# A change to a kernel

A Trainium2 kernel in raw Bass. Each change is traced through the code before it is run; then its result is given, and at the end why.

## The inputs

From the reference program:

~~~python
kernel_name = 'mk_macaron_d2_jaxref_r8_7d0402'
~~~

The reference program's inputs, by name, type and shape:

~~~text
L0_attn_x: float32 [8, 256, 128]
L0_attn_ln_scale: float32 [128]
L0_attn_ln_bias: float32 [128]
L0_attn_W_hidden: float32 [128, 512]
L0_attn_b_hidden: float32 [512]
L0_attn_W_qk: float32 [128, 128]
L0_attn_b_qk: float32 [128]
L0_attn_os_weight: float32 [2, 128]
L0_attn_os_bias: float32 [2, 128]
L0_attn_W_out: float32 [256, 128]
L0_attn_b_out: float32 [128]
L0_ffn_norm_scale: float32 [128]
L0_ffn_w_router: float32 [8, 128]
L0_ffn_w_up: float32 [8, 512, 128]
L0_ffn_w_down: float32 [8, 128, 256]
L1_attn_wq: float32 [128, 64]
L1_attn_bq: float32 [64]
L1_attn_wk: float32 [128, 64]
L1_attn_bk: float32 [64]
L1_attn_wv: float32 [128, 128]
L1_attn_bv: float32 [128]
L1_attn_wo: float32 [128, 128]
L1_attn_bo: float32 [128]
L1_ffn_norm_scale: float32 [128]
L1_ffn_w_router: float32 [8, 128]
L1_ffn_w_up: float32 [8, 704, 128]
L1_ffn_w_down: float32 [8, 128, 352]
~~~

## The kernel

This version passes the check below. Parts that the changes do not touch are left out, as marked.

~~~python
import concourse.bass as bass
from concourse import mybir
from contextlib import ExitStack
F32 = mybir.dt.float32
F32R = mybir.dt.float32r
BF16 = mybir.dt.bfloat16
I32 = mybir.dt.int32
ALU = mybir.AluOpType
ACT = mybir.ActivationFunctionType
AX = mybir.AxisListType
P = 128
NT = 512
TB = NT // P
NB = 4
E = 8
SEQ = 256
HID = 256
# ... lines 18 to 24 left out
BIAS = 2 * HID + 2 * P
HUGE = 3.0e38
GROUPS = [[0], [1], [2], [3]]
NG = len(GROUPS)
GROUP_OF = [g for b in range(NB) for g in range(NG) if b in GROUPS[g]]
TILES = [(2 * NT * len(g) + E * (P - 1)) // P for g in GROUPS]
CH = [TB * len(g) for g in GROUPS]
STEPS = sum(TILES)
START = [[s * STEPS + sum(TILES[:g]) for g in range(NG)] for s in range(4)]
# ... lines 34 to 71 stand in the diff
        if ROUND_AT[r_] == t_:
# ... lines 73 to 80 stand in the diff
    UP_TURN += [(n_, "both")] if LAYER[s_] == 0 else [(n_, "gate"), (n_, "up")]
UP_BANK = {turn: q for q, turn in enumerate(UP_TURN)}
class Links:
    def __init__(self, eng, sem):
        self.eng, self.sem, self.n = eng, sem, 0
    def __call__(self, ins):
        self.n += 1
        ins.then_inc(self.sem, 1)
        self.eng.wait_ge(self.sem, self.n)
def after(eng, sem, count):
    if count > 0:
        eng.wait_ge(sem, count)
def macaron(nc, x, up0, down0, up1, down1a, down1b, router, norm, att0_w, att0_qk, att0_out, att0_cols,
            att1_w, att1_out, bias_rows, out):
    ctx = ExitStack()
    with ctx:
        def sb(name, cols, dt=F32, rows=P):
            return ctx.enter_context(nc.sbuf_tensor(name, [rows, cols], dt))
        def sem(name):
            return ctx.enter_context(nc.semaphore(name))
        def bank(name):
            return ctx.enter_context(nc.psum_tensor(name, [P, NT], F32))
        upW = [sb(f"up{i}", 2 * HIDDEN[1] + PAD) for i in range(RING)]
# ... lines 104 to 110 stand in the diff
        xgT = [sb(f"rows_T{i}", NT) for i in range(3)]
        hid = [sb(f"hidden{i}", 3 * P) for i in range(4)]
        ysb = [sb(f"y_tile{i}", NT) for i in range(4)]
        gath = [sb(f"y_rows{i}", 2 * NT) for i in range(2)]
# ... lines 115 to 117 left out
        spare = sb("spare", 2)
        a_st = sb("a_stats", TB * 6)
        a_mv = sb("a_meanvar", TB * 2)
        a_ve = sb("a_var", TB)
        a_rs = sb("a_rstd", TB)
# ... lines 123 to 126 left out
        b_st = sb("b_stats", TB * 6)
        b_mv = sb("b_meanvar", TB * 2)
        b_ve = sb("b_var", 2 * TB)
        b_rs = sb("b_rstd", 2 * TB)
# ... lines 131 to 142 left out
        w1 = [sb(f"w_first{b}", TB) for b in range(NB)]
        w2 = [sb(f"w_second{b}", TB) for b in range(NB)]
# ... lines 145 to 150 left out
        base = sb("base", E)
# ... lines 152 to 157 left out
        eid = [sb(f"expert{g}", TILES[g], I32) for g in range(NG)]
        ident = sb("ident", P)
        ones = sb("ones", P)
        tri = sb("tri", P)
        before_me = sb("before_me", P)
# ... lines 163 to 175 stand in the diff
        w_hid = sb("a0_hidden", 2 * HID)
        w_qk = sb("a0_qk", P)
# ... lines 178 to 183 left out
        S = [bank(f"side{i}") for i in range(3)]
        xg_d = [nc.dram_tensor(f"rows_dram{g}", [TILES[g] * P, P], F32, kind="Internal").ap() for g in range(NG)]
        y_d = [nc.dram_tensor(f"y_dram{g}", [TILES[g] * P, P], F32, kind="Internal").ap() for g in range(NG)]
        x_loaded = [sem(f"x_loaded{b}") for b in range(NB)]
        norm_loaded = sem("norm_loaded")
        small_loaded = sem("small_loaded")
        up_loaded = [sem(f"up_loaded{i}") for i in range(RING)]
        bias_loaded = sem("bias_loaded")
        down_loaded = sem("down_loaded")
        down1_loaded = sem("down1_loaded")
        zero_stored = [sem(f"zero_stored{g}") for g in range(NG)]
# ... lines 195 to 210 stand in the diff
        av_ready, og_ready, ao_ready = sem("av_ready"), sem("og_ready"), sem("ao_ready")
        qkv_ready, min_ready, v_ready, exp_ready = sem("qkv_ready"), sem("min_ready"), sem("v_ready"), sem("exp_ready")
        phi_ready, kv_ready, kcum_ready, den_used = sem("phi_ready"), sem("kv_ready"), sem("kcum_ready"), sem("den_used")
        cum_ready, cum_used = sem("cum_ready"), sem("cum_used")
        att_ready, attT_ready, attT_used = sem("att_ready"), sem("attT_ready"), sem("attT_used")
        z_ready, skip_done = sem("z_ready"), sem("skip_done")
        zT_ready, score_ready, d_ready, th_ready = sem("zT_ready"), sem("score_ready"), sem("d_ready"), sem("th_ready")
        chosen_ready, rank_ready, pos_ready, eid_ready = sem("chosen_ready"), sem("rank_ready"), sem("pos_ready"), sem("eid_ready")
        dve_link = sem("dve_link")
        def xs(t, b, at=0, n=NT):
            return t[:, b * NT + at:b * NT + at + n]
# ... lines 222 to 225 left out
        def last_of(b):
            return b == GROUPS[GROUP_OF[b]][-1]
# ... lines 228 to 231 left out
        def _(sp):
            def load_x(b):
                sp.dma_start(tiles(xs(X, b)), x[b * NT:(b + 1) * NT, :].rearrange("(t p) d -> p t d", p=P)).then_inc(x_loaded[b], 16)
            def store_zeros(g):
                view = xg_d[g].rearrange("(p t) d -> p t d", p=P)
                for a in range(0, TILES[g], 4):
                    n = min(4, TILES[g] - a)
                    sp.dma_start(view[:, a:a + n, :], tiles(zeros[:, 0:n * P])).then_inc(zero_stored[g], 16)
            load_x(0)
            sp.dma_start(wn[:, :], norm).then_inc(norm_loaded, 16)
            sp.dma_start(wr[:, :], router).then_inc(norm_loaded, 16)
            sp.wait_ge(zeros_ready, 1)
            store_zeros(0)
            load_x(1)
            sp.dma_start(dn0[:, :], down0).then_inc(down_loaded, 16)
            load_x(2)
            load_x(3)
            sp.dma_start(stage[:, :], bias_rows).then_inc(bias_loaded, 16)
            for dst, src in ((w_hid, att0_w), (w_qk, att0_qk), (w_o0, att0_out), (cols0, att0_cols), (w_qkv, att1_w), (w_o1, att1_out)):
                sp.dma_start(dst[:, :], src).then_inc(small_loaded, 16)
            for g in range(1, NG):
                store_zeros(g)
            def load_rows(r):
                s, g, a, n = ROUNDS[r]
                sp.wait_ge(scattered[g], 16 * 2 * CH[g] * (s + 1))
                if r >= 4:
                    sp.wait_ge(s2_free, S2_TURN["rows", r - 4])
                sp.dma_start(tiles(xg[r % 4][:, 0:n * P]), xg_d[g][a * P:(a + n) * P, :].rearrange("(t p) d -> p t d", p=P)).then_inc(rows_loaded[r % 4], 16)
            def load_up(n):
# ... lines 261 to 264 left out
                if a == 0:
                    sp.wait_ge(eid_ready, gidx(s, g))
                if n >= RING:
                    sp.wait_ge(gate_done, n - RING + 1)
                    after(sp, up_done, n - RING + 1 - 2 * STEPS)
                v = sp.value_load(eid[g][0:1, a:a + 1], min_val=0, max_val=E - 1)
                sp.dma_start(upW[n % RING][:, 0:w], (up0, up1)[l][:, bass.ds(v * w, w)]).then_inc(up_loaded[n % RING], 16)
            def slot(t):
                if 0 <= t + AHEAD < SLOTS:
                    load_up(t + AHEAD)
                for r in range(len(ROUNDS)):
                    if END_ROUND[r] + STORE - 1 == t:
                        s, g, a, n = ROUNDS[r]
                        sp.wait_ge(y_done, r + 1)
                        sp.dma_start(y_d[g][a * P:(a + n) * P, :].rearrange("(t p) d -> p t d", p=P), tiles(ysb[r % 4][:, 0:n * P])).then_inc(y_stored[r % 4], 16)
                for r in range(len(ROUNDS)):
                    if LOAD_AT[r] == t:
                        load_rows(r)
                if t == 32:
# ... lines 284 to 291 stand in the diff
            sp.wait_ge(out_stored, 16 * NB)
        @block.gpsimd
        def _(pool):
# ... lines 295 to 297 left out
            last.then_inc(consts, 1)
            pool.memset(ident[:, :], 0.0).then_inc(const_base, 1)
# ... lines 300 to 305 stand in the diff
                pool.memset(tiles(prio[:, :], E)[:, :, e:e + 1], float(E - e))
            for j in range(max(TILES)):
                pool.memset(tile_no[:, j * E:(j + 1) * E], float(j))
            for j in range(JT):
                pool.memset(tiles(tile_rows[:, :], JT)[:, :, j:j + 1], float(j * P))
# ... lines 311 to 331 stand in the diff
                        if s1 == 0:
                            pool.wait_ge(zero_stored[g], 16 * ((TILES[g] + 3) // 4))
                    for at in (2 * c, 2 * c + 1):
                        pool.indirect_dma_start(out=xg_d[g], out_offset=bass.IndirectOffsetOnAxis(ap=pos[g][:, at:at + 1], axis=0),
                                                in_=xs(Z, GROUPS[g][c // TB], c % TB * P, P), in_offset=None,
                                                bounds_check=TILES[g] * P - 1, oob_is_err=False).then_inc(scattered[g], 16)
            def gather(s, b, o):
                g = GROUP_OF[b]
                c = o - GATHER
                if 0 <= c < TB:
                    if c == 0:
                        for r in range(len(ROUNDS)):
                            if ROUNDS[r][0:2] == (s, g):
                                pool.wait_ge(y_stored[r % 4], 16 * (r // 4 + 1))
                        after(pool, combined, NB * s + b - 1)
                    i = TB * GROUPS[g].index(b) + c
                    for k2 in range(2):
# ... lines 349 to 355 stand in the diff
                    if t == 0:
                        pool.wait_ge(phi_ready, ka)
# ... lines 358 to 361 left out
                    pool.tensor_tensor(R[3 + t].rearrange("p (h f g) -> p h f g", f=F, g=G),
                                       kk.unsqueeze(3).to_broadcast([P, HEADS, F, G]),
                                       vv.unsqueeze(2).to_broadcast([P, HEADS, F, G]), ALU.mult).then_inc(kv_ready, 1)
            def slot(t):
                for s, b, o in chains(t):
                    if s in (0, 2):
# ... lines 368 to 374 stand in the diff
                slot(t)
        @block.scalar
        def _(act):
            def store_zeros(g):
                per = TILES[g] * P // P
# ... lines 380 to 383 left out
            def store_y(r):
# ... lines 385 to 388 left out
                act.activation(ysb[r % 4][:, 0:n * P], Y[r % 2][:, 0:n * P], ACT.Copy).then_inc(y_done, 1)
# ... lines 390 to 395 left out
            def rows(r):
                s, g, a, n = ROUNDS[r]
                act.wait_ge(rows_T, r + 1)
                act.activation(xgT[r % 3][:, 0:n * P], S[2][:, 0:n * P], ACT.Copy, scale=wn[:, LAYER[s]:LAYER[s] + 1]).then_inc(s2_free, 1)
# ... lines 400 to 409 stand in the diff
                    else:
                        act.activation(th[:, :], lg[:, :], ACT.Tanh, scale=0.5).then_inc(th_ready, 1)
            def attention(l, j, ka):
                if j == 7:
                    act.wait_ge(ynT_ready, ka + 4 * l)
                    if l == 0:
                        act.activation(xT[:, :], S[1][:, :], ACT.Identity, scale=cols0[:, 0:1], bias=cols0[:, 1:2]).then_inc(xT_ready, 1)
                    else:
                        act.activation(xT[:, :], S[1][:, :], ACT.Copy).then_inc(xT_ready, 1)
                if l == 0:
# ... lines 420 to 424 left out
                    if j in (11, 12):
                        q = j - 11
                        act.wait_ge(sim_ready, 2 * ka - 1 + q)
                        act.activation(R[6 + q], S[1 - q][:, :], ACT.Relu, scale=1.0 / SEQ).then_inc(relu_ready, 1)
                else:
                    if j in (10, 13):
# ... lines 431 to 435 left out
                        act.activation(tiles(R[1][:, q * SEQ:(q + 1) * SEQ]), tiles(S[q][:, :], 2 * P)[:, :, P:2 * P], ACT.Copy).then_inc(v_ready, 1)
# ... lines 437 to 440 left out
                    if j == 20:
                        act.wait_ge(attT_ready, ka)
                        act.activation(R[1], S[1][:, :], ACT.Copy).then_inc(attT_used, 1)
            def slot(t):
# ... lines 445 to 449 left out
                for r in range(len(ROUNDS)):
                    if ROUND_AT[r] == t:
                        rows(r)
                for s, b, o in chains(t):
                    if s in (0, 2):
# ... lines 455 to 467 stand in the diff
        @block.vector
        def _(dve):
            link = Links(dve, dve_link)
            def mult(n):
# ... lines 472 to 480 left out
                dve.tensor_tensor(h, u, h, ALU.mult).then_inc(mult_done, 1)
            def stats(b, st):
# ... lines 483 to 529 stand in the diff
                g = GROUP_OF[b]
                c0 = TB * GROUPS[g].index(b)
# ... lines 532 to 554 stand in the diff
                    link(dve.tensor_reduce(m1[:, :], v(sc), AX.X, ALU.max))
# ... lines 556 to 568 stand in the diff
                    if l == 0:
                        dve.tensor_tensor(lg[:, 0:TB], m1[:, :], m2[:, :], ALU.subtract).then_inc(d_ready, 1)
# ... lines 571 to 582 stand in the diff
                    total = S[2][:, n * E:(n + 1) * E]
                    many = tiles(over_tile[:, :], JT)
                    link(dve.tensor_tensor(many, over(total, JT), tiles(tile_rows[:, :], JT), ALU.is_gt))
                    link(dve.tensor_reduce(n_tiles[:, :], many, AX.X, ALU.add))
                    link(dve.tensor_tensor_scan(end_tile[:, :], ones[:, 0:E], n_tiles[:, :], 0.0, ALU.mult, ALU.add))
                    link(dve.tensor_tensor(base[:, :], end_tile[:, :], n_tiles[:, :], ALU.subtract))
                    first_row = base[:, :].unsqueeze(1).to_broadcast([P, n, E])
                    ro = tiles(row_of[:, 0:n * E], E)
                    dve.scalar_tensor_tensor(ro, first_row, float(P), tiles(S[2][:, 0:n * E], E), ALU.mult, ALU.add).then_inc(s2_free, 1)
                    dve.wait_ge(s2_free, S2_TURN["rank", s1, b])
                    both = row_pick[:, 0:n * 2 * E].rearrange("p (c k e) -> p c k e", k=2, e=E)
                    link(dve.tensor_tensor(both, picked, ro.unsqueeze(2).to_broadcast([P, n, 2, E]), ALU.mult))
                    link(dve.tensor_reduce(pos_f[:, 0:2 * n], tiles(row_pick[:, 0:n * 2 * E], E), AX.X, ALU.add))
                    dve.tensor_copy(pos[g][:, :], pos_f[:, 0:2 * n]).then_inc(pos_ready, 1)
                    ended = tiles(is_end[0:1, 0:t * E], E)
                    link(dve.tensor_tensor(ended, end_tile[0:1, :].unsqueeze(1).to_broadcast([1, t, E]), tiles(tile_no[0:1, 0:t * E], E), ALU.is_le))
                    link(dve.tensor_reduce(eid_f[0:1, 0:t], ended, AX.X, ALU.add))
                    dve.tensor_scalar(eid[g][0:1, :], eid_f[0:1, 0:t], float(E - 1), None, ALU.min).then_inc(eid_ready, 1)
            def weights(l, b, k):
# ... lines 602 to 605 left out
                else:
                    link(dve.tensor_scalar(thn[:, :], th[:, :], -1.0, 1.0, ALU.mult, ALU.add))
                    link(dve.reciprocal(thn[:, :], thn[:, :]))
                    link(dve.scalar_tensor_tensor(lg[:, :], th[:, :], 1.0, thn[:, :], ALU.add, ALU.mult))
                    link(dve.tensor_reduce(wsum[:, :], tiles(lg[:, 0:TB * E], E), AX.X, ALU.add))
                    link(dve.reciprocal(wsum[:, :], wsum[:, :]))
# ... lines 612 to 621 stand in the diff
                        dve.wait_ge(proj_used, 5 * ka - 4)
                        link(dve.tensor_scalar(R[1], R[0], cols0[:, 5:6], cols0[:, 7:8], ALU.mult, ALU.add))
                        dve.tensor_scalar(R[0], R[0], cols0[:, 6:7], cols0[:, 8:9], ALU.mult, ALU.add).then_inc(qk_ready, 1)
                    if j in (11, 12):
                        q = j - 11
                        dve.wait_ge(relu_ready, 2 * ka - 1 + q)
                        dve.tensor_tensor(R[6 + q], R[6 + q], R[6 + q], ALU.mult).then_inc(sq_ready, 1)
                    if j in (13, 14):
                        q = j - 13
                        dve.wait_ge(av_ready, 2 * ka - 1 + q)
                        gate = tiles(region[:, 2 * NT:4 * NT], NT)[:, :, q * SEQ:(q + 1) * SEQ]
# ... lines 633 to 639 stand in the diff
                        dve.wait_ge(qkv_ready, 2 * ka - 1 + q)
                        dve.tensor_scalar(tiles(R[2][:, q * SEQ:(q + 1) * SEQ]), tiles(S[q][:, :], 2 * P)[:, :, 0:P], 0.0, None,
# ... lines 642 to 648 left out
                    if j == 15:
                        dve.wait_ge(kcum_ready, ka)
                        dve.tensor_tensor(tiles(kden[:, :], 64), tiles(S[0][:, 0:TB * 64], 64), tiles(R[0])[:, :, 0:64], ALU.mult).then_inc(den_used, 1)
# ... lines 652 to 655 left out
                    if j in (16, 17, 18, 19):
# ... lines 657 to 659 left out
                        dve.tensor_tensor(R[2].rearrange("p (h f g) -> p h f g", f=F, g=G),
                                          S[(t + 1) % 2][:, :].rearrange("p (h f g) -> p h f g", f=F, g=G),
                                          qq.unsqueeze(3).to_broadcast([P, HEADS, F, G]), ALU.mult).then_inc(cum_used, 1)
                        dve.wait_ge(cum_used, 4 * ka - 3 + t)
                        link(dve.tensor_reduce(xT[:, t * P:(t + 1) * P].rearrange("p (h g) -> p h g", g=G),
                                               R[2].rearrange("p (h f g) -> p h g f", f=F, g=G), AX.X, ALU.add))
                    if j == 19:
                        o = xT[:, :].rearrange("p (a g) -> p a g", g=G)
# ... lines 668 to 680 stand in the diff
                    if s in (0, 2):
# ... lines 682 to 693 stand in the diff
        @block.tensor
        def _(pe):
# ... lines 696 to 723 left out
            def up(n):
# ... lines 725 to 731 left out
                if a % 4 == 0:
                    pe.wait_ge(s2_free, S2_TURN["rows", r])
# ... lines 734 to 754 left out
            def rows(r):
                s, g, a, n = ROUNDS[r]
                pe.wait_ge(rows_loaded[r % 4], 16 * (r // 4 + 1))
                claim("rows", r)
                for c in range(n):
                    last = pe.transpose(S[2][:, c * P:(c + 1) * P], xg[r % 4][:, c * P:(c + 1) * P], ident[:, :])
                last.then_inc(rows_T, 1)
            def route(s1, b, o):
# ... lines 763 to 780 stand in the diff
                    pe.matmul(S[2][:, 0:(n + 1) * E], before_b[:, :], chosen[g][:, :], start=True, stop=False)
                    for c in range(n):
                        col = chosen[g][:, c * E:(c + 1) * E].unsqueeze(1).to_broadcast([P, n - c, E])
                        last = pe.matmul(tiles(S[2][:, (c + 1) * E:(n + 1) * E], E), ones_b[:, :], col, start=False, stop=(c == n - 1))
                    last.then_inc(rank_ready, 1)
            def attention(l, j, ka):
                if j == 7:
                    if l == 0 and ka == 1:
                        pe.wait_ge(small_loaded, 16 * 6)
                        pe.wait_ge(bias_split, 1)
# ... lines 791 to 794 left out
                if l == 0:
                    if j == 8:
                        pe.wait_ge(xT_ready, ka)
                        pe.matmul(S[0][:, :], w_qk[:, :], xT[:, :], start=True, stop=True).then_inc(proj_ready, 1)
                    if j in (8, 9):
# ... lines 800 to 802 left out
                        pe.matmul(S[1 - c][:, :], w_hid[:, HID + c * P:HID + (c + 1) * P], xT[:, :], start=True, stop=True).then_inc(proj_ready, 1)
                    if j in (9, 10):
                        q = j - 9
                        pe.wait_ge(proj_used, 5 * ka - 3 + q)
# ... lines 807 to 813 stand in the diff
                        pe.wait_ge(proj_used, 5 * ka - 1 + q)
                        pe.wait_ge(qk_ready, ka)
                        for t in range(2):
                            last = pe.matmul(S[1 - q][:, t * SEQ:(t + 1) * SEQ], R[0][:, q * SEQ + t * P:q * SEQ + (t + 1) * P],
# ... lines 818 to 827 left out
                    if j == 15:
                        pe.wait_ge(og_ready, 2 * ka)
                        for t in range(TB):
# ... lines 831 to 837 stand in the diff
                        q = j - 8
                        pe.wait_ge(xT_ready, NB + ka)
# ... lines 840 to 846 stand in the diff
                        for t in range(TB):
                            o = S[0][:, t * 64:(t + 1) * 64]
                            last = pe.matmul(o, tri[:, :], R[0][:, t * P + 64:(t + 1) * P], start=True, stop=(t % 2 == 0))
                            if t % 2:
                                last = pe.matmul(o, ones[:, :], R[0][:, (t - 1) * P + 64:t * P], start=False, stop=True)
# ... lines 852 to 866 left out
                    if j == 20:
                        pe.wait_ge(att_ready, ka)
                        for t in range(TB):
                            last = pe.transpose(S[1][:, t * P:(t + 1) * P], xT[:, t * P:(t + 1) * P], ident[:, :])
                        last.then_inc(attT_ready, 1)
                    if j == 21:
                        pe.wait_ge(attT_used, ka)
# ... lines 874 to 880 stand in the diff
                    up(t)
                if 0 <= t - DOWN < SLOTS:
                    down(t - DOWN)
                for r in range(len(ROUNDS)):
                    if ROUND_AT[r] == t:
                        rows(r)
                for s, b, o in chains(t):
                    if s in (0, 2):
# ... lines 889 to 896 stand in the diff
                slot(t)
_OUTS = [((8, 256, 128), "float32")]
def kernel(**inputs):
# ... lines 900 to 906 left out
    def down(w, first, rows, chunks):
        part = w[:, :, first:first + rows * chunks]
        e, d, _ = part.shape
# ... lines 910 to 913 left out
    arrays = {
# ... lines 915 to 926 left out
                          osw[0], osw[1], osb[0], osb[1]),
# ... lines 928 to 934 stand in the diff
    for name, a in arrays.items():
        a = np.ascontiguousarray(a)
        feed[f"in_{name}"] = a
        args.append(nc.dram_tensor(f"in_{name}", a.shape, mybir.dt.from_np(a.dtype), kind="ExternalInput").ap())
# ... lines 939 to 942 left out
~~~

## The check

Each version is built for the chip and then run in the instruction-level simulator with its race detector on. The run must end, and the outputs must be finite and agree with the reference within bounds. A version can fail by a data race, a semaphore race, a deadlock, NaN or inf, wrong values, a read of memory that it has not written, or a refusal by the build. The simulator fills memory that was never written with NaN and refuses most reads of bytes that still belong to an earlier tile.

## Change 1, to the kernel above

~~~diff
--- before.py
+++ after.py
@@ -34,38 +34,35 @@
 SLOTS = 4 * STEPS
 PHASE = [(s, g) for s in range(4) for g in range(NG) for _ in range(TILES[g])]
 ROUNDS = [(s, g, a, min(4, TILES[g] - a)) for s in range(4) for g in range(NG) for a in range(0, TILES[g], 4)]
-ROUND_AT = [START[s][g] + a - 2 for s, g, a, n in ROUNDS]
 END_ROUND = [START[s][g] + a + n for s, g, a, n in ROUNDS]
 ROUND_OF = [r for r, (s, g, a, n) in enumerate(ROUNDS) for _ in range(n)]
-LOAD_AT = [t - 2 for t in ROUND_AT]
+GATHER = 3
+STORE = 3
 DOWN = 2
-STORE = 3
-GATHER = 3
-COMBINE = (10, 13, 8, 9)
-T_AT = (10, None, 8, None)
-R_AT = (20, 16, 23, None)
-R_FIRST = 0
-SCATTER = (8, 9, 13, None)
-SCATTER_FIRST = 8
-Z_T, SCORE, RANK, ASSIGN, WEIGHTS, SKIP = 2, 3, 6, 7, 8, 2
-LEAD = 22
+ROWS_AT = 2
+LOAD_ROWS = 2
+LEAD = 41
+COMBINE = ((10, 11), (13, 14), (8, 9), (9, 10))
+ATTENTION = ({3: 11, 4: 12, 5: 13, 6: 14, 7: 16, 8: 17, 9: 18, 10: 19, 11: 20, 12: 21, 13: 22, 14: 23, 15: 24},
+             None,
+             {3: 9, 4: 10, 5: 11, 6: 12, 7: 14, 8: 15, 9: 16, 10: 17, 11: 18, 12: 19, 13: 20, 14: 21, 15: 22, 16: 23, 17: 23, 18: 24, 19: 24, 20: 25, 21: 26},
+             None)
+ROUTE = ({"stats": 20, "guess": 21, "root": 22, "norm": 23, "skip": 24, "z": 25, "score": 26, "first": 27, "second": 28, "rank": 29, "assign": 30, "weights": 31, "scatter": 31},
+         {"stats": 25, "guess": 26, "root": 27, "norm": 28, "skip": 29, "z": 30, "score": 31, "first": 32, "second": 33, "rank": 34, "assign": 35, "weights": 36, "scatter": 36},
+         {"stats": 15, "guess": 16, "root": 17, "norm": 18, "skip": 19, "z": 20, "score": 21, "first": 22, "second": 23, "rank": 24, "assign": 25, "weights": 26, "scatter": 27},
+         {"stats": 27, "guess": 28, "root": 29, "norm": 30, "skip": 31, "z": 32, "score": 33, "first": 34, "second": 35, "rank": 36, "assign": 37, "weights": 38, "scatter": 38})
 SPAN = 60
-FIRST_SLOT = -22
+FIRST_SLOT = -30
 END_SLOT = SLOTS + 14
-T_STAGES = ([(4,), (5,)] + [(j,) for j in range(7, 16)],
-            [(4,), (5,)] + [(j,) for j in range(7, 16)] + [(16, 17), (18, 19), (20,), (21,)])
+ROUND_AT = [START[s][g] + a - ROWS_AT for s, g, a, n in ROUNDS]
+LOAD_AT = [t - LOAD_ROWS for t in ROUND_AT]
 def end_of(s, b):
     g = GROUP_OF[b]
     return START[0][g] - LEAD if s < 0 else START[s][g] + TILES[g]
 def chains(t):
     return [(s, b, t - end_of(s, b)) for s in range(-1, 4) for b in range(NB) if 0 <= t - end_of(s, b) < SPAN]
 def t_stages(s, o):
-    stages = T_STAGES[s // 2]
-    return stages[o - T_AT[s]] if 0 <= o - T_AT[s] < len(stages) else ()
-def route_at(s):
-    return R_FIRST if s < 0 else R_AT[s]
-def scatter_at(s):
-    return SCATTER_FIRST if s < 0 else SCATTER[s]
+    return [j for j, at in ATTENTION[s].items() if at == o]
 S2_TURN = {}
 for t_ in range(FIRST_SLOT, END_SLOT):
     for r_ in range(len(ROUNDS)):
@@ -73,8 +70,8 @@
             S2_TURN["rows", r_] = len(S2_TURN) + 1
     for s_, b_, o_ in chains(t_):
         if s_ < 3:
-            for name_, at_ in (("z", Z_T), ("score", SCORE), ("rank", RANK)):
-                if o_ == route_at(s_) + at_ and (name_ != "rank" or b_ == GROUPS[GROUP_OF[b_]][-1]):
+            for name_ in ("z", "score", "rank"):
+                if o_ == ROUTE[s_ + 1][name_] and (name_ != "rank" or b_ == GROUPS[GROUP_OF[b_]][-1]):
                     S2_TURN[name_, s_ + 1, b_] = len(S2_TURN) + 1
 UP_TURN = []
 for n_, (s_, g_) in enumerate(PHASE):
@@ -104,7 +101,7 @@
         dn0 = sb("down0", E * 2 * P)
         dn1a = sb("down1_a", E * 2 * P)
         dn1b = sb("down1_b", E * P, rows=96)
-        stage = sb("bias_stage", BIAS, rows=2)
+        stage = sb("bias_stage", BIAS, rows=3)
         X = sb("x_res", NB * NT)
         Z = sb("rms_out", NB * NT)
         xg = [sb(f"rows{i}", NT) for i in range(4)]
@@ -163,13 +160,13 @@
         before_b = sb("before_b", P, BF16)
         ones_b = sb("ones_b", P, BF16)
         half_step = sb("newton", 2 * TB)
-        row1 = sb("minus_row1", 1, rows=2)
-        onesR = sb("ones_r", P, F32R, rows=2)
+        row1 = sb("minus_row1", 1, rows=3)
+        row2 = sb("minus_row2", 1, rows=3)
         prio = sb("priority", TB * E)
         tile_no = sb("tile_no", max(TILES) * E)
         tile_rows = sb("tile_rows", E * JT)
         zeros = sb("zeros", NT)
-        brows = sb("bias_rows", BIAS, F32R, rows=2)
+        brows = sb("bias_rows", BIAS, BF16, rows=3)
         bias_v, bias_o0, bias_qkv, bias_o1 = (brows[:, a:z] for a, z in ((0, HID), (HID, HID + P), (HID + P, 2 * HID + P), (2 * HID + P, BIAS)))
         wr = sb("router", 2 * E)
         wn = sb("norm", 2)
@@ -195,16 +192,16 @@
         scattered = [sem(f"scattered{g}") for g in range(NG)]
         rows_loaded = [sem(f"rows_loaded{i}") for i in range(4)]
         y_stored = [sem(f"y_stored{i}") for i in range(4)]
-        gathered = [sem(f"gathered{b}") for b in range(NB)]
+        gathered = [[sem(f"gathered{b}_{h}") for h in range(2)] for b in range(NB)]
         out_stored = sem("out_stored")
         zeros_ready = sem("zeros_ready")
         consts, const_base, const_pe = sem("consts"), sem("const_base"), sem("const_pe")
-        bias_hi, bias_split = sem("bias_hi"), sem("bias_split")
+        bias_split = sem("bias_split")
         rows_T, rows_ready, s2_free = sem("rows_T"), sem("rows_ready"), sem("s2_free")
         gate_done, up_done = sem("gate_done"), sem("up_done")
         silu_done, mult_done = sem("silu_done"), sem("mult_done")
         down_done, y_done = sem("down_done"), sem("y_done")
-        x_done, combined = sem("x_done"), sem("combined")
+        x_done, combined = [sem(f"x_done{s}") for s in range(4)], sem("combined")
         yn_ready, ynT_ready, xT_ready = sem("yn_ready"), sem("ynT_ready"), sem("xT_ready")
         proj_ready, proj_used = sem("proj_ready"), sem("proj_used")
         qk_ready, sim_ready, relu_ready, sq_ready = sem("qk_ready"), sem("sim_ready"), sem("relu_ready"), sem("sq_ready")
@@ -284,8 +281,8 @@
                     sp.dma_start(dn1a[:, :], down1a).then_inc(down1_loaded, 16)
                     sp.dma_start(dn1b[:, :], down1b).then_inc(down1_loaded, 16)
                 for s, b, o in chains(t):
-                    if s == 3 and o == COMBINE[s]:
-                        sp.wait_ge(x_done, NB * 3 + b + 1)
+                    if s == 3 and o == COMBINE[s][1]:
+                        sp.wait_ge(x_done[s], b + 1)
                         sp.dma_start(out[b * NT:(b + 1) * NT, :].rearrange("(t p) d -> p t d", p=P), tiles(xs(X, b))).then_inc(out_stored, 16)
             for t in range(FIRST_SLOT, END_SLOT):
                 slot(t)
@@ -300,6 +297,7 @@
             pool.memset(tri[:, :], 1.0).then_inc(const_base, 1)
             pool.memset(before_me[:, :], 1.0).then_inc(const_base, 1)
             pool.memset(row1[:, :], -1.0).then_inc(const_base, 1)
+            pool.memset(row2[:, :], -1.0).then_inc(const_base, 1)
             pool.memset(ones[:, :], 1.0)
             pool.memset(ones_b[:, :], 1.0)
             for e in range(E):
@@ -311,21 +309,23 @@
             for g in range(NG):
                 last = pool.memset(chosen[g][:, CH[g] * E:(CH[g] + 1) * E], 0.0)
             last.then_inc(consts, 1)
-            pool.wait_ge(const_base, 4)
+            pool.wait_ge(const_base, 5)
             pool.affine_select(out=ident[:, :], in_=ident[:, :], compare_op=ALU.not_equal, fill=1.0, base=0,
                                pattern=[[-1, P]], channel_multiplier=1).then_inc(consts, 1)
             pool.affine_select(out=row1[:, :], in_=row1[:, :], compare_op=ALU.is_gt, fill=0.0, base=0,
+                               pattern=[[0, 1]], channel_multiplier=1).then_inc(consts, 1)
+            pool.affine_select(out=row2[:, :], in_=row2[:, :], compare_op=ALU.is_gt, fill=0.0, base=-1,
                                pattern=[[0, 1]], channel_multiplier=1).then_inc(consts, 1)
             pool.affine_select(out=tri[:, :], in_=tri[:, :], compare_op=ALU.is_ge, fill=0.0, base=0,
                                pattern=[[1, P]], channel_multiplier=-1).then_inc(consts, 1)
             pool.affine_select(out=before_me[:, :], in_=before_me[:, :], compare_op=ALU.is_gt, fill=0.0, base=0,
                                pattern=[[1, P]], channel_multiplier=-1).then_inc(consts, 1)
-            pool.wait_ge(consts, 6)
+            pool.wait_ge(consts, 7)
             pool.tensor_copy(before_b[:, :], before_me[:, :]).then_inc(const_pe, 1)
             def route(s1, b, o):
                 k = NB * s1 + b + 1
                 g = GROUP_OF[b]
-                c = o - scatter_at(s1 - 1)
+                c = o - ROUTE[s1]["scatter"]
                 if last_of(b) and 0 <= c < CH[g]:
                     if c == 0:
                         pool.wait_ge(pos_ready, gidx(s1, g))
@@ -349,7 +349,7 @@
                         at = 2 * i + k2
                         pool.indirect_dma_start(out=gath[b % 2][:, (TB * k2 + c) * P:(TB * k2 + c + 1) * P], out_offset=None,
                                                 in_=y_d[g], in_offset=bass.IndirectOffsetOnAxis(ap=pos[g][:, at:at + 1], axis=0),
-                                                bounds_check=TILES[g] * P - 1, oob_is_err=False).then_inc(gathered[b], 16)
+                                                bounds_check=TILES[g] * P - 1, oob_is_err=False).then_inc(gathered[b][c // 2], 16)
             def attention(l, j, ka):
                 if l == 1 and j in (13, 14, 15, 16):
                     t = j - 13
@@ -368,7 +368,7 @@
                         for j in t_stages(s, o):
                             attention(s // 2, j, b + 1)
                     if s < 3:
-                        route(s + 1, b, o - route_at(s))
+                        route(s + 1, b, o)
                     if s >= 0:
                         gather(s, b, o)
             for t in range(FIRST_SLOT, END_SLOT):
@@ -400,10 +400,10 @@
             def route(s1, b, o):
                 l = LAYER[s1]
                 k = NB * s1 + b + 1
-                if o == Z_T:
+                if o == ROUTE[s1]["z"]:
                     act.wait_ge(zT_ready, k)
                     act.activation(zT[:, :], S[2][:, :], ACT.Copy, scale=wn[:, l:l + 1]).then_inc(s2_free, 1)
-                if o == RANK:
+                if o == ROUTE[s1]["rank"]:
                     act.wait_ge(d_ready, k)
                     if l == 0:
                         act.activation(th[:, 0:TB], lg[:, 0:TB], ACT.Tanh, scale=0.5).then_inc(th_ready, 1)
@@ -455,13 +455,9 @@
                         for j in t_stages(s, o):
                             attention(s // 2, j, b + 1)
                     if s < 3:
-                        route(s + 1, b, o - route_at(s))
-                if t == 1:
-                    act.wait_ge(bias_loaded, 16)
-                    act.activation(brows[:, :], stage[:, :], ACT.Copy).then_inc(bias_hi, 1)
-            act.wait_ge(consts, 6)
+                        route(s + 1, b, o)
+            act.wait_ge(consts, 7)
             act.activation(spare[:, 0:1], ones[:, 0:1], ACT.Silu)
-            act.activation(onesR[:, :], ones[0:2, :], ACT.Copy)
             act.wait_ge(norm_loaded, 32)
             for t in range(FIRST_SLOT, END_SLOT):
                 slot(t)
@@ -483,47 +479,52 @@
                 for t in range(TB):
                     last = dve.bn_stats(st[:, 6 * t:6 * t + 6], xs(X, b, t * P, P))
                 link(last)
-            def rsqrt(y, v):
-                n = v.shape[1]
-                t = half_step[:, 0:n]
-                link(dve.tensor_scalar(y[:, :].bitcast(I32), v[:, :].bitcast(I32), -0.5, 1597463007.0, ALU.mult, ALU.add))
-                for _ in range(3):
-                    link(dve.tensor_tensor(t, y[:, :], y[:, :], ALU.mult))
-                    link(dve.scalar_tensor_tensor(t, t, -0.5, v[:, :], ALU.mult, ALU.mult))
-                    link(dve.scalar_tensor_tensor(y[:, :], t, 1.5, y[:, :], ALU.add, ALU.mult))
-            def rstd(st, mv, ve, rs, eps2, first):
+            def variance(st, mv, ve, eps2, first):
                 for t in range(TB):
                     last = dve.bn_aggr(mv[:, 2 * t:2 * t + 2], st[:, 6 * t:6 * t + 6])
                 link(last)
                 var = mv[:, 1:2 * TB:2]
-                if eps2 is None:
-                    link(dve.tensor_scalar(ve[:, :], var, 1e-5, None, ALU.add))
-                    rsqrt(rs, ve)
-                    return
-                link(dve.tensor_scalar(ve[:, 0:TB], var, 1e-5, None, ALU.add))
-                both = ve[:, TB:2 * TB] if first else ve[:, :]
-                link(dve.scalar_tensor_tensor(both, ve[:, 0:TB], eps2, var, ALU.mult, ALU.add))
-                rsqrt(rs, ve)
+                ins = dve.tensor_scalar(ve[:, 0:TB], var, 1e-5, None, ALU.add)
+                if eps2 is not None:
+                    link(ins)
+                    both = ve[:, TB:2 * TB] if first else ve[:, 0:TB]
+                    ins = dve.scalar_tensor_tensor(both, ve[:, 0:TB], eps2, var, ALU.mult, ALU.add)
+                return ins
+            def newton(y, v, steps):
+                n = v.shape[1]
+                t = half_step[:, 0:n]
+                for _ in range(steps):
+                    link(dve.tensor_tensor(t, y[:, :], y[:, :], ALU.mult))
+                    link(dve.scalar_tensor_tensor(t, t, -0.5, v[:, :], ALU.mult, ALU.mult))
+                    link(dve.scalar_tensor_tensor(y[:, :], t, 1.5, y[:, :], ALU.add, ALU.mult))
+            def guess(y, v):
+                link(dve.tensor_scalar(y[:, :].bitcast(I32), v[:, :].bitcast(I32), -0.5, 1597463007.0, ALU.mult, ALU.add))
+                newton(y, v, 1)
             def normalise(dst, b, mv, rs):
                 for c in range(TB):
                     last = dve.tensor_scalar(dst[:, c * P:(c + 1) * P], xs(X, b, c * P, P), mv[:, 2 * c:2 * c + 1], rs[:, c:c + 1],
                                              ALU.subtract, ALU.mult)
                 return last
             def combine(s, b, o):
-                if o != COMBINE[s]:
-                    return
-                dve.wait_ge(gathered[b], 16 * 2 * TB * (s + 1))
-                dve.wait_ge(skip_done, NB * s + b + 1)
-                for k2, wk in ((0, w1[b]), (1, w2[b])):
-                    for c in range(TB):
-                        last = dve.scalar_tensor_tensor(xs(X, b, c * P, P), gath[b % 2][:, (TB * k2 + c) * P:(TB * k2 + c + 1) * P], wk[:, c:c + 1],
-                                                        xs(X, b, c * P, P), ALU.mult, ALU.add)
-                    if k2 == 0:
+                for h in range(2):
+                    if o != COMBINE[s][h]:
+                        continue
+                    dve.wait_ge(gathered[b][h], 16 * TB * (s + 1))
+                    if h == 0:
+                        dve.wait_ge(skip_done, NB * s + b + 1)
+                    for k2, wk in ((0, w1[b]), (1, w2[b])):
+                        for c in (2 * h, 2 * h + 1):
+                            last = dve.scalar_tensor_tensor(xs(X, b, c * P, P), gath[b % 2][:, (TB * k2 + c) * P:(TB * k2 + c + 1) * P], wk[:, c:c + 1],
+                                                            xs(X, b, c * P, P), ALU.mult, ALU.add)
+                        if k2 == 0:
+                            link(last)
+                    if h == 0:
                         link(last)
-                last.then_inc(combined, 1)
-                dve.wait_ge(combined, NB * s + b + 1)
-                if s in (1, 3):
-                    dve.memset(spare[:, 0:1], 0.0).then_inc(x_done, 1)
+                        continue
+                    last.then_inc(combined, 1)
+                    dve.wait_ge(combined, NB * s + b + 1)
+                    if s in (1, 3):
+                        dve.memset(spare[:, 0:1], 0.0).then_inc(x_done[s], 1)
             def route(s1, b, o):
                 l = LAYER[s1]
                 k = NB * s1 + b + 1
@@ -532,23 +533,28 @@
                 v = lambda t: tiles(t[:, :], E)
                 picked = pick[g][:, :].rearrange("p (c k e) -> p c k e", k=2, e=E)
                 oh1, oh2 = (picked[:, c0:c0 + TB, i, :] for i in range(2))
-                if o == 0:
+                at = ROUTE[s1]
+                if o == at["stats"]:
                     if s1 == 0:
                         dve.wait_ge(x_loaded[b], 16)
                     else:
-                        dve.wait_ge(x_done, k - NB)
+                        dve.wait_ge(x_done[s1 - 1], b + 1)
                     stats(b, b_st)
+                if o == at["guess"]:
+                    link(variance(b_st, b_mv, b_ve, 1e-6, True))
+                    guess(b_rs, b_ve)
+                if o == at["root"]:
+                    newton(b_rs, b_ve, 2)
                 mu = b_mv[:, 0:2 * TB:2]
-                if o == 1:
-                    rstd(b_st, b_mv, b_ve, b_rs, 1e-6, True)
+                if o == at["norm"]:
                     normalise(xs(Z, b), b, b_mv, b_rs[:, TB:2 * TB]).then_inc(z_ready, 1)
-                if o == SKIP:
+                if o == at["skip"]:
                     dve.tensor_scalar(b_mul[:, :], b_rs[:, 0:TB], 0.5, 1.0, ALU.mult, ALU.add)
                     link(dve.scalar_tensor_tensor(b_add[:, :], mu, -0.5, b_rs[:, 0:TB], ALU.mult, ALU.mult))
                     for c in range(TB):
                         last = dve.tensor_scalar(xs(X, b, c * P, P), xs(X, b, c * P, P), b_mul[:, c:c + 1], b_add[:, c:c + 1], ALU.mult, ALU.add)
                     last.then_inc(skip_done, 1)
-                if o == SCORE:
+                if o == ROUTE[s1]["score"]:
                     dve.wait_ge(score_ready, k)
                     dve.tensor_copy(sc[:, :], S[2][:, 0:TB * E]).then_inc(s2_free, 1)
                     dve.wait_ge(s2_free, S2_TURN["score", s1, b])
@@ -556,13 +562,13 @@
                     link(dve.tensor_tensor(v(e1), v(sc), over(m1[:, :], E), ALU.is_equal))
                     link(dve.tensor_tensor(e1[:, :], e1[:, :], prio[:, :], ALU.mult))
                     link(dve.tensor_reduce(pm[:, :], v(e1), AX.X, ALU.max))
-                if o == SCORE + 1:
+                if o == ROUTE[s1]["first"]:
                     link(dve.tensor_tensor(oh1, v(e1), over(pm[:, :], E), ALU.is_equal))
                     link(dve.scalar_tensor_tensor(v(rest), oh1, -HUGE, v(sc), ALU.mult, ALU.add))
                     link(dve.tensor_reduce(m2[:, :], v(rest), AX.X, ALU.max))
                     link(dve.tensor_tensor(v(e1), v(rest), over(m2[:, :], E), ALU.is_equal))
                     link(dve.tensor_tensor(e1[:, :], e1[:, :], prio[:, :], ALU.mult))
-                if o == SCORE + 2:
+                if o == ROUTE[s1]["second"]:
                     link(dve.tensor_reduce(pm[:, :], v(e1), AX.X, ALU.max))
                     link(dve.tensor_tensor(oh2, v(e1), over(pm[:, :], E), ALU.is_equal))
                     dve.tensor_tensor(tiles(chosen[g][:, c0 * E:(c0 + TB) * E], E), oh1, oh2, ALU.add).then_inc(chosen_ready, 1)
@@ -571,12 +577,12 @@
                     else:
                         dve.tensor_tensor(lg[:, TB * E:TB * (E + 1)], m2[:, :], m1[:, :], ALU.subtract)
                         dve.tensor_tensor(tiles(lg[:, 0:TB * E], E), v(sc), over(m1[:, :], E), ALU.subtract).then_inc(d_ready, 1)
-                if o == WEIGHTS:
+                if o == ROUTE[s1]["weights"]:
                     weights(l, b, k)
             def assign(s1, b, o):
                 g = GROUP_OF[b]
                 picked = pick[g][:, :].rearrange("p (c k e) -> p c k e", k=2, e=E)
-                if o == ASSIGN and last_of(b):
+                if o == ROUTE[s1]["assign"] and last_of(b):
                     n = CH[g]
                     t = TILES[g]
                     dve.wait_ge(rank_ready, gidx(s1, g))
@@ -612,10 +618,14 @@
                     link(dve.tensor_scalar(w1[b][:, :], wsum[:, :], 0.5, None, ALU.mult))
                     link(dve.tensor_tensor(w2[b][:, :], w1[b][:, :], lg[:, TB * E:TB * (E + 1)], ALU.mult))
             def attention(l, s, j, b, ka):
+                if j == 3:
+                    stats(b, a_st)
                 if j == 4:
-                    stats(b, a_st)
+                    link(variance(a_st, a_mv, a_ve, 1e-5 if l == 0 else None, False))
+                    guess(a_rs, a_ve)
                 if j == 5:
-                    rstd(a_st, a_mv, a_ve, a_rs, 1e-5 if l == 0 else None, False)
+                    newton(a_rs, a_ve, 2)
+                if j == 6:
                     normalise(R[0], b, a_mv, a_rs).then_inc(yn_ready, 1)
                 if l == 0:
                     if j == 9:
@@ -633,7 +643,7 @@
                         dve.tensor_tensor(gate, tiles(S[1 - q][:, :], SEQ), gate, ALU.mult).then_inc(og_ready, 1)
                     if j == 15:
                         dve.wait_ge(ao_ready, ka)
-                        dve.tensor_tensor(xs(X, b), xs(X, b), S[1][:, :], ALU.add).then_inc(x_done, 1)
+                        dve.tensor_tensor(xs(X, b), xs(X, b), S[1][:, :], ALU.add).then_inc(x_done[s], 1)
                 else:
                     if j in (9, 10):
                         q = j - 9
@@ -668,13 +678,13 @@
                         dve.tensor_tensor(o, o, over(rden[:, :], G), ALU.mult).then_inc(att_ready, 1)
                     if j == 21:
                         dve.wait_ge(ao_ready, NB + ka)
-                        dve.tensor_tensor(xs(X, b), xs(X, b), S[0][:, :], ALU.add).then_inc(x_done, 1)
+                        dve.tensor_tensor(xs(X, b), xs(X, b), S[0][:, :], ALU.add).then_inc(x_done[s], 1)
             def slot(t):
                 if 0 <= t < SLOTS:
                     mult(t)
                 for s, b, o in chains(t):
                     if s < 3:
-                        assign(s + 1, b, o - route_at(s))
+                        assign(s + 1, b, o)
                 for s, b, o in chains(t):
                     if s >= 0:
                         combine(s, b, o)
@@ -682,12 +692,15 @@
                         for j in t_stages(s, o):
                             attention(s // 2, s, j, b, b + 1)
                     if s < 3:
-                        route(s + 1, b, o - route_at(s))
+                        route(s + 1, b, o)
                 if t == 1:
-                    dve.wait_ge(bias_hi, 1)
-                    dve.scalar_tensor_tensor(brows[:, :], brows[:, :].bitcast(F32), row1[:, 0:1], stage[:, :],
-                                             ALU.mult, ALU.add).then_inc(bias_split, 1)
-            dve.wait_ge(consts, 6)
+                    dve.wait_ge(bias_loaded, 16)
+                    link(dve.tensor_copy(brows[:, :], stage[:, :]))
+                    link(dve.scalar_tensor_tensor(stage[:, :], brows[:, :], row1[:, 0:1], stage[:, :], ALU.mult, ALU.add))
+                if t == 2:
+                    link(dve.tensor_copy(brows[:, :], stage[:, :]))
+                    dve.scalar_tensor_tensor(brows[:, :], brows[:, :], row2[:, 0:1], stage[:, :], ALU.mult, ALU.add).then_inc(bias_split, 1)
+            dve.wait_ge(consts, 7)
             dve.wait_ge(norm_loaded, 32)
             for t in range(FIRST_SLOT, END_SLOT):
                 slot(t)
@@ -763,18 +776,18 @@
                 l = LAYER[s1]
                 k = NB * s1 + b + 1
                 g = GROUP_OF[b]
-                if o == Z_T:
+                if o == ROUTE[s1]["z"]:
                     pe.wait_ge(z_ready, k)
                     claim("z", s1, b)
                     for t in range(TB):
                         last = pe.transpose(S[2][:, t * P:(t + 1) * P], xs(Z, b, t * P, P), ident[:, :])
                     last.then_inc(zT_ready, 1)
-                if o == SCORE:
+                if o == ROUTE[s1]["score"]:
                     claim("score", s1, b)
                     for t in range(TB):
                         last = pe.matmul(S[2][:, t * E:(t + 1) * E], zT[:, t * P:(t + 1) * P], wr[:, l * E:(l + 1) * E], start=True, stop=True)
                     last.then_inc(score_ready, 1)
-                if o == RANK and last_of(b):
+                if o == ROUTE[s1]["rank"] and last_of(b):
                     n = CH[g]
                     pe.wait_ge(chosen_ready, k)
                     claim("rank", s1, b)
@@ -807,7 +820,7 @@
                         for t in range(2):
                             o = S[1 - q][:, t * HID:(t + 1) * HID]
                             pe.matmul(o, xT[:, (2 * q + t) * P:(2 * q + t + 1) * P], w_hid[:, 0:HID], start=True, stop=False)
-                            last = pe.matmul(o, onesR[:, :], bias_v, start=False, stop=True)
+                            last = pe.matmul(o, ones_b[0:3, :], bias_v, start=False, stop=True)
                         last.then_inc(proj_ready, 1)
                     if j in (10, 11):
                         q = j - 10
@@ -831,7 +844,7 @@
                             o = S[1][:, t * P:(t + 1) * P]
                             for c in range(2):
                                 pe.matmul(o, R[2 + c][:, t * P:(t + 1) * P], w_o0[:, c * P:(c + 1) * P], start=(c == 0), stop=False)
-                            last = pe.matmul(o, onesR[:, :], bias_o0, start=False, stop=True)
+                            last = pe.matmul(o, ones_b[0:3, :], bias_o0, start=False, stop=True)
                         last.then_inc(ao_ready, 1)
                 else:
                     if j in (8, 9):
@@ -840,7 +853,7 @@
                         for t in range(2):
                             o = S[q][:, t * 2 * P:(t + 1) * 2 * P]
                             pe.matmul(o, xT[:, (2 * q + t) * P:(2 * q + t + 1) * P], w_qkv[:, :], start=True, stop=False)
-                            last = pe.matmul(o, onesR[:, :], bias_qkv, start=False, stop=True)
+                            last = pe.matmul(o, ones_b[0:3, :], bias_qkv, start=False, stop=True)
                         last.then_inc(qkv_ready, 1)
                     if j == 14:
                         pe.wait_ge(phi_ready, ka)
@@ -874,7 +887,7 @@
                         for t in range(TB):
                             o = S[0][:, t * P:(t + 1) * P]
                             pe.matmul(o, R[1][:, t * P:(t + 1) * P], w_o1[:, :], start=True, stop=False)
-                            last = pe.matmul(o, onesR[:, :], bias_o1, start=False, stop=True)
+                            last = pe.matmul(o, ones_b[0:3, :], bias_o1, start=False, stop=True)
                         last.then_inc(ao_ready, 1)
             def slot(t):
                 if 0 <= t < SLOTS:
@@ -889,8 +902,8 @@
                         for j in t_stages(s, o):
                             attention(s // 2, j, b + 1)
                     if s < 3:
-                        route(s + 1, b, o - route_at(s))
-            pe.wait_ge(consts, 6)
+                        route(s + 1, b, o)
+            pe.wait_ge(consts, 7)
             pe.wait_ge(const_pe, 1)
             pe.wait_ge(norm_loaded, 32)
             for t in range(FIRST_SLOT, END_SLOT):
@@ -928,7 +941,7 @@
         "att1_w": np.concatenate([g["L1_attn_wq"], g["L1_attn_wk"], g["L1_attn_wv"]], axis=1),
         "att1_out": g["L1_attn_wo"],
         "bias_rows": np.stack([np.concatenate([bh[:HID], g["L0_attn_b_out"], g["L1_attn_bq"], g["L1_attn_bk"],
-                                               g["L1_attn_bv"], g["L1_attn_bo"]])] * 2),
+                                               g["L1_attn_bv"], g["L1_attn_bo"]])] * 3),
     }
     nc = bacc.Bacc("TRN2", target_bir_lowering=False, num_devices=1)
     feed, args = {}, []
~~~

### Trace

1. Hunks in order.
- Tables: `LEAD` 41, `FIRST_SLOT` -30, per-section `COMBINE`, `ATTENTION`, `ROUTE`; `S2_TURN` is built from `ROUTE`.
- `stage`, `row1` and `brows` get three rows; `row2` is new; `onesR` goes; `brows` becomes BF16.
- `gathered` becomes [b][h], `x_done` becomes [s], `bias_hi` goes.
- SP: the output wait is `x_done[s]`.
- Pool: one more memset and affine_select; `const_base` 5, `consts` 7; scatter uses `ROUTE`; gather increments by `c // 2`.
- ACT: the bias split leaves, and route slots are absolute.
- DVE: `rstd` splits into `variance`, `guess`, `newton`; `combine` runs in halves; the bias is split in three.
- PE: four bias matmuls use `ones_b[0:3, :]`.
- Host: `* 3`.

2. Numbers. TILES = (1024+1016)//128 = 15 for each group, STEPS = 60, SLOTS = 240. `end_of(-1, g)` = 15g-41; `end_of(s, g)` = 60s+15(g+1). Do any events fall outside the slots? Group 0's first event is offset 20, slot -21, after -30. The last is s=3, b=3: end 240, combine at 249 and 250, below 254. Largest offset is 38+3 = 41, under SPAN. All are reached.

3. Do scatters precede row loads?
- s1=0, g=0: assign at slot -11, scatter at -10..-7, first load at 0-2-2 = -4.
- s1=1, g=0: end 15, assign 50, scatter 51..54, load 56.
- s1=2, g=0: end 75, scatter 102..105, load 116.
- s1=3, g=0: end 135, assign 172, scatter 173..176, load 176. SP merely waits on `scattered` there; the pool's slot 176 needs no later SP work.

4. Could `load_up` stall SP into a cycle? It waits on `eid_ready` at slot 60s-AHEAD, with AHEAD left out. For n=180 SP waits for DVE slot 172 (previously 165). DVE's assign at 172 needs PE's rank at slot 171, which comes after `rows` in that slot, whose `rows_loaded` needs SP slot 169. A cycle would need SP to stop at or before slot 169, so AHEAD of about 11 or more. The definition is not printed, so this stays an unclosed margin, not a finding.

5. Do overlapping chains clobber single scratch buffers? Within one section batches are 15 apart and route from stats to weights takes 12 slots or fewer, so none overlap. Across sections the tight pair is s=0, b=3 (end 60: stats 85, skip 89, z 90, score 91, second 93, rank 94, assign 95, weights 96) against s=1, b=0 (end 75: stats 90, norm 93, skip 94, z 95, score 96, second 98, rank 99). `b_st`, `b_mv`, `b_rs` end at 89, before 90. `sc` is overwritten at 96, but DVE visits chains with s ascending, so `weights` of b=3 comes first. `lg` is rewritten at 98. `th` is rewritten by ACT only after `d_ready` from DVE's 98, behind weights. `zT` at 95 is written after `zT_ready`, behind PE's score matmuls in order. Counts k=8 then k=9 stay in order.

6. Does `S2_TURN` agree with PE's claims? The table runs rows, then chains by s and b; PE's `slot` runs up, down, rows, then chains. A chain has one of z, score, rank per slot. Does a claim after rank block its own release? Rank at 94 is freed by assign, which DVE does in 95 right after `mult(95)`; `up(95)` is issued at the top of PE's slot 95, before any claim there. On `s2_free`, `up` waits only for an earlier rows turn. No cycle.

7. Combine halves. Per b, s: c=0,1 and k2=0,1 give 4 DMAs, 64 on `gathered[b][0]`; c=2,3 give 64 on `gathered[b][1]`. The wait is `16 * TB * (s + 1)` = 64, 128, 192, 256. Can the next section's gathers fill an earlier count? They wait on `after(pool, combined, NB * s + b - 1)`, beyond this batch's combine. The same line protects `gath[b % 2]`: only h=1 does `last.then_inc(combined, 1)`. `skip_done` is awaited at h=0, which runs a slot earlier. Each k2=0 write to X is linked before k2=1 reads it.

8. `x_done`. Section 0 increments at j=15 (offset 24), stats at 25; section 1 at combine h=1 (14), stats at 15; section 2 at j=21 (26), stats at 27; section 3 at 10, SP's store at 10. Each wait is b+1 on its own semaphore. Attention stats at 11 and 9 share a slot with combine h=1, but `combine` is called first and waits on `combined`. All are met.

9. Attention schedule. s=0 spans 11..24 with the next batch at 26. s=2 spans 9..26, while the next batch's stats fall at 24: only `a_st`. Its `variance` at 25 and `newton` at 26 touch `a_mv`, `a_ve`, `a_rs`, already consumed at 12. `normalise(R[0]...)` falls at 27, after j=21 has waited `ao_ready`. `half_step` is shared, but every `newton` op is linked and carries nothing across slots. The iteration count is 1+2 = 3, as before.

10. `variance`. The route form writes eps variance to columns 0:TB and the second to TB:2*TB, linked between, and `guess` covers eight columns. The attention form with eps2 None returns the first op, which the caller links. Every column read is written.

11. Bias split. `row1` keeps -1 where p>0: [0,-1,-1]; `row2` where p-1>0: [0,0,-1]. At t=1, brows = h and stage = [b, b-h, b-h]. At t=2, brows = [h, m, m], then [h, m, (b-h)-m]. Summed by three ones this is b to about 24 bits. The steps are linked; the final one increments `bias_split`, awaited by PE before its first attention at slot 31. DVE waited `consts` 7, and `bias_loaded` covers three-row `stage`. Matmul operands are both BF16 on three partitions at partition 0; the output is FP32 PSUM. The Trainium skill's accumulation rules are per matmul flag, not per input type, so the mixed group adds. PE waits `consts` 7 and `ones_b` precedes the increment of the `chosen` memset on the pool.

12. Counting constants. `const_base`: ident, tri, before_me, row1, row2 = 5. `consts`: two from memsets plus five selects = 7. All four consumers wait 7. Semaphores grow by 4+3-1 = 6; SBUF shrinks. The printed lines leave no use of `onesR` or `bias_hi`.

13. Weighing. No fault follows from the printed lines. The riskiest new access is the half combine reading `gath`, closed by `dve.wait_ge(gathered[b][h], 16 * TB * (s + 1))`. The residual risk is the later `eid_ready` against the unprinted AHEAD. The forecast is a pass.

Verdict before the run: it passes the check (chance of passing: 82 in 100).

### Result

The version passed the check.

## Why change 1 passed

A near version failed with a data race:

~~~text
RaceCondition: Single-core race (core 0)
READ(x_res) without proper synchronization with prior op WRITE(x_res) which is DVE instruction #1505, but this READ is only synchronized with DVE instructions through #1503.
Prior Instruction I-8832 : DVE TensorTensor wait:S[ao_ready]>=8 out=[dt.float32@x_res_set+1536:[[2048, 128], [1, 512]]] in=[dt.float32@x_res_set+1536:[[2048, 128], [1, 512]], dt.float32@side0_set:[[512, 128], [1, 512]]] op=AluOpType.add  update:S[x_done]++1
Current Instruction I-8837 : DVE BNStats wait:S[x_done]>=12 out=[dt.float32@b_stats_set:[[24, 128], [1, 6]]] in=[dt.float32@x_res_set+1536:[[2048, 128], [1, 128]]] 
~~~

From that version to this one (the hunks that bear on the fault; 2 others are left out):

~~~diff
--- before.py
+++ after.py
@@ -202,5 +202,5 @@
         silu_done, mult_done = sem("silu_done"), sem("mult_done")
         down_done, y_done = sem("down_done"), sem("y_done")
-        x_done, combined = sem("x_done"), sem("combined")
+        x_done, combined = [sem(f"x_done{s}") for s in range(4)], sem("combined")
         yn_ready, ynT_ready, xT_ready = sem("yn_ready"), sem("ynT_ready"), sem("xT_ready")
         proj_ready, proj_used = sem("proj_ready"), sem("proj_used")
@@ -525,5 +525,5 @@
                     dve.wait_ge(combined, NB * s + b + 1)
                     if s in (1, 3):
-                        dve.memset(spare[:, 0:1], 0.0).then_inc(x_done, 1)
+                        dve.memset(spare[:, 0:1], 0.0).then_inc(x_done[s], 1)
             def route(s1, b, o):
                 l = LAYER[s1]
@@ -539,5 +539,5 @@
                         dve.wait_ge(x_loaded[b], 16)
                     else:
-                        dve.wait_ge(x_done, k - NB)
+                        dve.wait_ge(x_done[s1 - 1], b + 1)
                     stats(b, b_st)
                 if o == at["guess"]:
@@ -679,5 +679,5 @@
                     if j == 21:
                         dve.wait_ge(ao_ready, NB + ka)
-                        dve.tensor_tensor(xs(X, b), xs(X, b), S[0][:, :], ALU.add).then_inc(x_done, 1)
+                        dve.tensor_tensor(xs(X, b), xs(X, b), S[0][:, :], ALU.add).then_inc(x_done[s], 1)
             def slot(t):
                 if 0 <= t < SLOTS:
~~~

The easiest place to break is the hand-over of `X` from section 2's last attention to section 3's route. For s=2, b=3, `end_of` is 180 and `ATTENTION[2]` puts j=21 at offset 26, so the residual add falls at slot 206. For s=3, b=0 the end is 195 and `COMBINE[3][1]` is 10, so `dve.memset(spare[:, 0:1], 0.0)` increments at slot 205, before that add.

With one shared `x_done`, sections 0 and 1 give 8 and s=2, b=0..2 give 3. The memset makes 12 and the b=3 add only 13. The stats at slot 207 wait for `k - NB` = 12, which the memset already meets. The message shows this: an add behind `ao_ready>=8` (NB+ka, b=3) on `x_res_set+1536`, then BNStats with `x_done>=12`, ordered only through #1503 (likely the memset) and not the add #1505.

Here `.then_inc(x_done[s], 1)` and `dve.wait_ge(x_done[s1 - 1], b + 1)` count section 2 alone, so 4 needs the b=3 add. The rule, from message and code, is that a count proves its engine's instructions only through its own increments, not a later one; the VectorE page says the DRAIN does not make a same-engine read-after-write safe. The earlier kernel also shared the counter, but ordered the add at slot 202 and the memset at 204.

On a chip. No chip run of this version is shown, and a pass in the simulator leaves that open.

The trace in hindsight. The forecast was right. Step 8 decided it: "Each wait is b+1 on its own semaphore" closes the real risk. It did not notice that sections 2 and 3 now increment in crossed order, slots 205 and 206, and step 13 named `gath` as riskiest instead.

The recounted slots, the 64-per-section gather counts, `const_base` 5 and `consts` 7 all hold.

Step 4 rested on the left-out `AHEAD`. The pass shows no hang in the simulator and so settles that doubt for this build.

To carry over. When a schedule change moves events of different sections that increment one shared semaphore, list the increments in their new issue order and check that each waited count still includes the producer meant.
